# A change to a kernel

A Trainium2 kernel in Tile. Each change is traced through the code before it is run; then its result is given, and at the end why.

## The inputs

From the reference program:

~~~python
kernel_name = 'mk_conv_preact_d2_conv_nchw48_42d280'
~~~

The reference program's inputs, by name, type and shape:

~~~text
x: float32 [1, 48, 256, 256]
L0_conv_w_qkv: float32 [144, 48]
L0_conv_w_dw: float32 [144, 1, 3, 3]
L0_conv_temperature: float32 [8, 1, 1]
L0_conv_w_proj: float32 [48, 48]
L1_conv_Ws: float32 [3, 64, 64]
L1_conv_Hs: float32 [3, 64, 64]
L1_conv_Cs: float32 [3, 48, 48]
~~~

## The kernel

This version passes the check below. Parts that the changes do not touch are left out, as marked.

~~~python
import math
from contextlib import ExitStack
import concourse.bass as bass
import concourse.tile as tile
from concourse import mybir
from concourse._compat import with_exitstack
from concourse.masks import make_identity
F32 = mybir.dt.float32
F32R = mybir.dt.float32r
AF = mybir.ActivationFunctionType
ALU = mybir.AluOpType
AX = mybir.AxisListType
PSUM = bass.MemoryType.PSUM
DRAM = bass.MemoryType.DRAM
C = 48
H = W = 256
HALF = H // 2
P2 = 2 * C
KS = 4
KK = KS * KS
NH = 8
HD = C * KK // NH
NT = (H // KS) * (W // KS)
NBORDER = (H // KS + 2) * (W // KS + 2) - NT
EPS = 1e-5
TMAX = 60.0
CH = 7
CR = 9
HC = 3 * C // NH
NP1 = CH * HC
NZ = NP1 // 3
PX = W // KS
H0 = 2
M0 = H0 * HC
M1 = (NH - H0) * HC
GROUPS = [(0, H0), (H0, NH)]
NOT = 3
TP = 256
T3 = 3
WS = 64
# ... lines 41 to 56 left out
):
    nc = tc.nc
    xc = x.rearrange("b c y x -> (b c) y x")
    oc = out.rearrange("b c y x -> (b c) y x")
    const = ctx.enter_context(tc.tile_pool(name="const", bufs=1))
    dram = ctx.enter_context(tc.tile_pool(name="dram", bufs=1, space=DRAM))
    TR = 2 * CR * KS + (CH - 1) * CR * KS
    CN = CR * PX
    t1 = [dram.tile([(h1 - h0) * HC, TR, W + 2], F32, name=f"t1_{h0}") for h0, h1 in GROUPS]
    qkv = [dram.tile([3, 3, CH, HD, CN + PX], F32, name=f"qkv{h}") for h in range(NH)]
    os_ = dram.tile([NT // TP, C * KK, TP], F32, name="os_")
    x1s = dram.tile([C, H, W], F32, name="x1s")
    ident = const.tile([128, 128], F32, name="ident")
    make_identity(nc, ident)
    ones = const.tile([C, 128], F32, name="ones")
    nc.vector.memset(ones, 1.0)
    tb = const.tile([1, NH], F32, name="tb")
    nc.gpsimd.dma_start(out=tb, in_=temp.rearrange("h a b -> (a b) h"))
    gm = const.tile([P2, P2], F32, name="gm")
    nc.gpsimd.dma_start(out=gm, in_=gmat)
    wq = const.tile([P2, 2 * M0], F32, name="wq")
    nc.vector.memset(wq, 0.0)
    wr = const.tile([64 + C, M1], F32, name="wr")
    wp = const.tile([P2, P2], F32, name="wp")
# ... lines 81 to 90 left out
    dwt = const.tile([NP1, NH, 9], F32, name="dwt")
# ... lines 92 to 96 left out
    nmx = const.tile([128, NH * NT // 128], F32, name="nmx")
    nc.vector.memset(nmx, 0.0)
    mean0 = const.tile([P2, 1], F32, name="mean0")
    rstd0 = const.tile([P2, 1], F32, name="rstd0")
    mean1 = const.tile([P2, 1], F32, name="mean1")
    rstd1 = const.tile([P2, 1], F32, name="rstd1")
    bias = const.tile([128, 2], F32, name="bias")
    same = const.tile([NP1, NP1], F32, name="same")
    nmul = const.tile([NP1, NH], F32, name="nmul")
    nadd = const.tile([NP1, 1], F32, name="nadd")
    nmul3 = const.tile([NP1, NH], F32, name="nmul3")
    def group_stats(st, mean, rstd, pool, pspool, behind=lambda: None):
        mv = pool.tile([P2, 2], F32, name="mv")
        nc.vector.bn_aggr(mv, st.rearrange("p n s -> p (n s)"))
        pm = pspool.tile([P2, 1], F32, name="pm", tag="pstat")
        nc.tensor.matmul(pm, lhsT=gm, rhs=mv[:, 0:1], start=True, stop=True)
        behind()
        nc.vector.tensor_copy(mean, pm)
        d = pool.tile([P2, 1], F32, name="gsd")
        nc.vector.tensor_sub(d, mv[:, 0:1], mean)
        e = pool.tile([P2, 1], F32, name="gse")
        nc.vector.scalar_tensor_tensor(e, d, d, mv[:, 1:2], ALU.mult, ALU.add)
        pv = pspool.tile([P2, 1], F32, name="pv", tag="pstat")
        nc.tensor.matmul(pv, lhsT=gm, rhs=e, start=True, stop=True)
        behind()
        f = pool.tile([P2, 1], F32, name="gsf")
        nc.vector.tensor_scalar_add(f, pv, EPS)
        g = pool.tile([P2, 1], F32, name="gsg")
        nc.scalar.activation(g, f, AF.Sqrt)
        nc.vector.reciprocal(rstd, g)
        return mv, e
    def pointwise(ps, dst, xs, on_vector=False):
        nc.tensor.matmul(ps[: 2 * M0], lhsT=wq, rhs=xs.rearrange("p a b -> p (a b)"), start=True, stop=True)
        src = ps[: 2 * M0].rearrange("p (a b) -> p a b", a=2)
        dst = dst[:, :, 1 : W + 1]
        if on_vector:
            nc.vector.tensor_scalar_add(dst, src, bias[: 2 * M0, 0:1])
        else:
            nc.scalar.activation(dst, src, AF.Identity, bias=bias[: 2 * M0, 0:1])
    def both_halves(t, y, n, base=0):
        return [t[:, base + s * HALF + y : base + s * HALF + y + n, :] for s in range(2)]
    class Strip:
        def __init__(self, j):
            self.j = j
        def load(self):
            self.xs = cv.tile([64 + C, 2, W], F32, name="xs", bufs=3)
            for s, rows in enumerate(both_halves(xc, 2 * self.j, 2)):
                nc.sync.dma_start(out=self.xs[s * 64 : s * 64 + C], in_=rows)
        def run(self, ps):
            self.ot = ots[self.j % len(ots)]
            for s in range(2):
                r = slice(s * 64, s * 64 + C)
                nc.tensor.matmul(
                    ps[:M1, s, :], lhsT=wr[r], rhs=self.xs[r].rearrange("p a b -> p (a b)"), start=True, stop=True
                )
            nc.scalar.activation(
                self.ot[:, :, 1 : W + 1],
                ps[:M1].rearrange("p s (a b) -> p (s a) b", a=2),
                AF.Identity,
                bias=bias[:M1, 1:2],
            )
        def store(self):
            for s, rows in enumerate(both_halves(t1[1], 2 * self.j, 2, base=1)):
                nc.sync.dma_start(out=rows, in_=self.ot[:, 2 * s : 2 * s + 2, :])
    class Depthwise:
        def __init__(self, h, r, pool=None):
            self.h, self.r = h, r
            self.pool, self.bufs = (pool, 4) if pool else (cv, 1)
        def load(self, engs=(nc.sync,)):
            g = [i for i, (h0, h1) in enumerate(GROUPS) if h0 <= self.h < h1][0]
            c0 = (self.h - GROUPS[g][0]) * HC
            self.pad = self.pool.tile([NP1, KS + 2, W + 2], F32, name="pad", bufs=2 * self.bufs)
            rows = t1[g][c0 : c0 + HC, self.r * KS : self.r * KS + CH * CR * KS, :]
            rows = rows.rearrange("(z c) (j y) x -> z j c y x", z=3, j=CH)[:, :, :, : KS + 2, :]
            for z in range(3):
                engs[z % len(engs)].dma_start(out=self.pad[z * NZ : (z + 1) * NZ], in_=rows[z])
        def first(self):
            self.acc = self.pool.tile([NP1, KS, W], F32, name="acc", bufs=2)
            nc.scalar.mul(self.acc, self.pad[:, 0:KS, 0:W], dwt[:, self.h, 0:1])
        def taps_on_tensor(self, diag, ps):
            for i in range(2):
                for tap in range(9):
                    dy, dx = divmod(tap, 3)
                    y = dy + 2 * i
                    nc.tensor.matmul(
                        ps[:, i, :],
                        lhsT=diag[:, tap, :],
                        rhs=self.pad[:, y : y + 2, dx : dx + W],
# ... lines 185 to 188 left out
        def tap(self, tap):
            dy, dx = divmod(tap, 3)
            nc.vector.scalar_tensor_tensor(
                self.acc,
                self.pad[:, dy : dy + KS, dx : dx + W],
                dwt[:, self.h, tap : tap + 1],
                self.acc,
                ALU.mult,
                ALU.add,
            )
        def square(self):
            self.sq = self.pool.tile([NP1, KS, W], F32, name="sq", tag="t4" if self.bufs == 1 else "sq", bufs=self.bufs)
            nc.scalar.activation(self.sq, self.acc, AF.Square)
        def reduce(self):
            self.ss = self.pool.tile([NP1, PX], F32, name="ss", bufs=self.bufs)
            nc.vector.tensor_reduce(self.ss, self.sq.rearrange("p a (x b) -> p x a b", b=KS), AX.XY, ALU.add)
        def norm(self):
            self.pn = one.tile([NP1, PX], F32, name="pn", tag="one")
            nc.tensor.matmul(self.pn, lhsT=same, rhs=self.ss, start=True, stop=True)
        def root(self, on_scalar=False):
            n = self.pool.tile([NP1, PX], F32, name="n", bufs=2)
            nc.vector.tensor_scalar_max(n, self.pn, 1e-24)
            y = self.pool.tile([NP1, PX], F32, name="y", bufs=2)
# ... lines 212 to 220 left out
            z = self.pool.tile([NP1, PX], F32, name="z", bufs=self.bufs)
# ... lines 222 to 230 left out
        def scale(self):
            acc = self.acc.rearrange("p a (x b) -> p a x b", b=KS)
            y = self.y.rearrange("p (u x v) -> p u x v", u=1, v=1).to_broadcast([NP1, KS, PX, KS])
            nc.vector.tensor_tensor(acc, acc, y, ALU.mult)
        def patches(self):
            self.o = self.pool.tile([NP1, KK, PX], F32, name="o", bufs=self.bufs)
            nc.scalar.copy(
                self.o.rearrange("p (a b) x -> p a b x", a=KS), self.acc.rearrange("p a (x b) -> p a b x", b=KS)
            )
        def high(self):
            self.oh = self.pool.tile([NP1, KK, PX], F32R, name="oh", bufs=self.bufs)
            nc.scalar.copy(self.oh, self.o)
        def low(self, eng=nc.vector):
            self.ol = self.pool.tile([NP1, KK, PX], F32R, name="ol", tag="t4", bufs=self.bufs)
            eng.tensor_sub(self.ol, self.o, self.oh.bitcast(F32))
        def store(self, parts=(0, 1, 2), eng=nc.gpsimd):
            px = slice(self.r * PX, (self.r + 1) * PX)
            for i in parts:
                p = slice(2 * NZ, NP1) if i == 2 else slice(0, 2 * NZ)
                eng.dma_start(
                    out=qkv[self.h][i].rearrange("z j (c k) n -> (z j c) k n", k=KK)[p, :, px],
                    in_=(self.o if i == 2 else (self.ol if i else self.oh).bitcast(F32))[p],
                )
    NB = NT // 128
    G = 2
    NM = NT // 512
    def load(to, src, n0, n1, eng=nc.sync):
        n = n0
        while n < n1:
            j = min(n // CN, CH - 1)
            m = min(n1, (j + 1) * CN if j < CH - 1 else NT)
            eng.dma_start(out=to[:, n - n0 : m - n0], in_=src[j, :, n - j * CN : m - j * CN])
            n = m
    def load_keys(kt, h, m, eng=nc.sync):
        col = m * 512, (m + 1) * 512
        k0, k1 = (qkv[h][i, 1] for i in range(2))
        to = kt.bitcast(F32)
        load(to[0:HD, 0, :], k0, *col, eng)
        load(to[HD:128, 0, :], k1[:, 0:32], *col, eng)
        load(to[0:64, 1, :], k1[:, 32:], *col, eng)
        load(to[64:128, 1, :], k1[:, 32:], *col, eng)
    def load_queries(qt, h, g):
        col = g * 256, (g + 1) * 256
        to = qt.bitcast(F32)
        for i in range(2):
            qi = qkv[h][i, 0]
            load(to[0:HD, i, :], qi, *col)
            load(to[HD:128, i, :], qi[:, 0:32], *col)
            load(to[i * 64 : (i + 1) * 64, 2, :], qi[:, 32:], *col)
    def logits(ps, qt, kts, q0, j):
        for i in range(2):
            for r in range(3):
                nc.tensor.matmul(
                    ps[:, i, :],
                    lhsT=qt[:, r, q0 : q0 + 128],
                    rhs=kts[2 * j + i][:, r // 2, :],
                    start=(r == 0),
                    stop=(r == 2),
                )
    def depthwise_all(h):
        rows = [Depthwise(h, r) for r in range(CR + 1)]
        rows[0].load()
        for i, d in enumerate(rows):
            if i < CR:
                rows[i + 1].load()
            d.first()
            for t in range(1, 9):
                d.tap(t)
            for f in (d.square, d.reduce, d.norm, d.root, d.scale, d.patches, d.high, d.low, d.store):
                f()
    def depthwise_first():
        with tc.tile_pool(name="dg", bufs=1) as dg, tc.tile_pool(name="dps", bufs=3, space=PSUM) as dps:
            diag = dg.tile([NP1, 9, NP1], F32, name="diag")
            for t in range(9):
                nc.gpsimd.tensor_scalar_mul(diag[:, t, :], ident[:NP1, :NP1], dwt[:, 0, t : t + 1])
            rows = [Depthwise(0, r, dg) for r in range(CR + 1)]
            on_tensor = [r for r in range(CR + 1) if r % 2 == 0 or r == CR]
            def taps(r):
                if r in on_tensor:
                    rows[r].taps_on_tensor(diag, dps.tile([NP1, 2, 512], F32, name="dps"))
                else:
                    rows[r].first()
                    for t in range(1, 9):
                        rows[r].tap(t)
            for d in rows[:2]:
                d.load((nc.sync, nc.scalar))
            for d in rows[2:6]:
                d.load()
            with tc.manual_schedule(engines={mybir.EngineType.PE}):
                taps(0)
                for i in range(0, CR + 1, 2):
                    if i + 1 not in on_tensor:
                        taps(i + 1)
                    taps(min(i + 2, CR))
                    for d in rows[i + 6 : i + 8]:
                        d.load()
                    for d in rows[i : i + 2]:
                        late = d.r >= CR - 1
                        d.square()
                        d.reduce()
                        d.norm()
                        d.root(on_scalar=True)
                        d.scale()
                        d.patches()
                        d.high()
                        d.store((0,), nc.sync)
                        d.low(nc.vector if late else nc.gpsimd)
                        d.store((1,), nc.sync if late else nc.gpsimd)
                        d.store((2,), nc.gpsimd if late else nc.sync)
    with tc.tile_pool(name="xn", bufs=1) as xnp, tc.tile_pool(name="cst", bufs=1) as cst, tc.tile_pool(
        name="nps", bufs=2, space=PSUM
    ) as nps, tc.tile_pool(name="pw", bufs=4, space=PSUM) as pw:
        zr = cst.tile([128, W + 2], F32, name="zr")
# ... lines 344 to 347 left out
        xr = xnp.tile([P2, HALF, W], F32, name="xr")
        parts = [16] * 7 + [8, 4, 4]
        st0 = cst.tile([P2, HALF * W // 512, 6], F32, name="st0")
# ... lines 351 to 363 left out
        for g, (w, k) in enumerate(((wq, P2), (wr, C))):
            m = w.shape[1]
            pb = nps.tile([128, 1], F32, name="pb0", tag="pstat")
            nc.tensor.matmul(pb[:m], lhsT=w[:k], rhs=mean0[:k], start=True, stop=True)
            nc.vector.tensor_scalar_mul(bias[:m, g : g + 1], pb[:m], -1.0)
        tabs = const.tile([1, 2], F32, name="tabs")
        nc.vector.tensor_reduce(tabs[:, 0:1], tb, AX.X, ALU.max)
        nc.vector.tensor_reduce(tabs[:, 1:2], tb, AX.X, ALU.min, negate=True)
        tlarge = const.tile([1, 1], F32, name="tlarge")
        nc.vector.tensor_reduce(tlarge, tabs, AX.X, ALU.max)
        large = const.tile([1, 1], mybir.dt.int32, name="large")
        nc.vector.tensor_single_scalar(large, tlarge, TMAX, ALU.is_gt)
        pick = cst.tile([2 * CH, NP1], F32, name="pick")
# ... lines 377 to 383 left out
        pk = nps.tile([NP1, NP1], F32, name="pk", bufs=1)
        nc.tensor.matmul(pk, lhsT=pick, rhs=pick, start=True, stop=True)
        nc.vector.tensor_copy(same, pk)
        row = cst.tile([1, NH + 1, NP1], F32, name="row")
# ... lines 388 to 393 left out
        nc.vector.memset(rv[:, :NH, 1], 1.0)
        nc.vector.memset(rv[:, NH, 2], 1.0)
        pr = nps.tile([NP1, NH + 1], F32, name="pr", bufs=1)
        for i in range(NH + 1):
            nc.tensor.matmul(pr[:, i : i + 1], lhsT=row[:, i, :], rhs=ones[0:1, 0:1], start=True, stop=True)
        nc.vector.tensor_copy(nmul, pr[:, :NH])
        nc.vector.tensor_copy(nadd, pr[:, NH : NH + 1])
        nc.vector.tensor_scalar_mul(nmul3, nmul, 0.375)
        OR = 8
        for y in range(0, HALF, OR):
            ot = xnp.tile([2 * M0, OR, W + 2], F32, name="ot0", bufs=4)
            nc.gpsimd.memset(ot[:, :, 0:1], 0.0)
            nc.gpsimd.memset(ot[:, :, W + 1 : W + 2], 0.0)
            for i in range(0, OR, 2):
                ps = pw.tile([128, 512], F32, name="pw")
                pointwise(ps, ot[:, i : i + 2, :], xr[:, y + i : y + i + 2, :], on_vector=(i // 2 % 2 == 1))
            for s, rows in enumerate(both_halves(t1[0], y, OR, base=1)):
                nc.sync.dma_start(out=rows, in_=ot[s * M0 : (s + 1) * M0])
    attention = ExitStack()
    convolution = ExitStack()
    cv = convolution.enter_context(tc.tile_pool(name="cv", bufs=1, side="right"))
    NX = 3
    one = attention.enter_context(tc.tile_pool(name="one", bufs=2, space=PSUM))
    ots = [cv.tile([M1, 4, W + 2], F32, name=f"ot{i}") for i in range(NOT)]
    for t in ots:
        nc.gpsimd.memset(t[:, :, 0:1], 0.0)
        nc.gpsimd.memset(t[:, :, W + 1 : W + 2], 0.0)
    depthwise_first()
    with tc.If(nc.values_load(large) > 0):
        with tc.tile_pool(name="sps", bufs=2, space=PSUM) as sps:
            for j in range(HALF // 2):
                w = Strip(j)
                w.load()
                w.run(sps.tile([128, 2, 512], F32, name="sps"))
                w.store()
        for h in range(1, NH):
            depthwise_all(h)
        with tc.tile_pool(name="mk", bufs=NM) as mk, tc.tile_pool(name="mq", bufs=2) as mq, tc.tile_pool(
            name="mps", bufs=2, space=PSUM
        ) as mps:
            for h in range(NH):
                kts = []
                for m in range(NM):
                    kt = mk.tile([128, 2, 512], F32R, name="mkt")
                    load_keys(kt, h, m)
                    kts.append(kt)
                for nb in range(NB):
                    if nb % 2 == 0:
                        qt = mq.tile([128, 3, 256], F32R, name="mqt")
                        load_queries(qt, h, nb // 2)
                    mx = mq.tile([128, 4], F32, name="mx")
                    for j in range(4):
                        ps = mps.tile([128, 2, 512], F32, name="mps")
                        logits(ps, qt, kts, nb % 2 * 128, j)
                        cut = mq.tile([128, 1024], F32, name="cut")
                        nc.vector.tensor_scalar(
                            cut, ps.rearrange("p a b -> p (a b)"), 1.0, 0.0, ALU.mult, ALU.max, accum_out=mx[:, j : j + 1]
                        )
                    b = h * NB + nb
                    nc.vector.tensor_reduce(nmx[:, b : b + 1], mx, AX.X, ALU.max, negate=True)
    with tc.tile_pool(name="ahead", bufs=2) as ah, tc.tile_pool(name="ae", bufs=3) as ae, tc.tile_pool(
        name="asm", bufs=6
    ) as asm, tc.tile_pool(name="ao", bufs=1) as ao, tc.tile_pool(name="big", bufs=3, space=PSUM) as big:
        NK = 4
        NS = 3
        RP = TP // PX * KS
        NG = NB // G
        keys, queries, values, oaccs = {}, {}, {}, {}
        def load_key(h, m, eng=nc.sync):
            keys[h, m] = ah.tile([128, 2, 512], F32R, name="kt", bufs=14)
            load_keys(keys[h, m], h, m, eng)
        def load_query(h, g):
            queries[h, g] = ah.tile([128, 3, 256], F32R, name="qt", bufs=2)
            load_queries(queries[h, g], h, g)
        def load_value(h, m):
            vt = ah.tile([HD, 4 * 128], F32, name="vt")
            load(vt, qkv[h][2, 2], m * 512, (m + 1) * 512)
            values[h, m] = vt
        def turn(h, m):
            ps = one.tile([128, 4, HD], F32, name="pst", tag="one")
            for i in range(4):
                nc.tensor.transpose(ps[:, i, :], values[h, m][:, i * 128 : (i + 1) * 128], ident[:HD, :HD])
            vT = ah.tile([128, 4, HD], F32, name="vT", bufs=9)
            nc.scalar.copy(vT, ps)
            values[h, m] = vT
        border = ao.tile([128, 1], F32, name="border")
        nc.vector.memset(border, math.log(NBORDER))
        def scores(h, nb, behind=None):
            b = h * NB + nb
            e = ae.tile([128, NT], F32, name="e")
            zs = asm.tile([128, 5], F32, name="zs")
            nc.scalar.activation(zs[:, 4:5], nmx[:, b : b + 1], AF.Exp, bias=border)
            kts = [keys[h, m] for m in range(NM)]
            for j in range(4):
                ps = big.tile([128, 2, 512], F32, name="big")
                logits(ps, queries[h, nb // 2], kts, nb % 2 * 128, j)
                nc.scalar.activation(
                    e[:, j * 1024 : (j + 1) * 1024],
                    ps.rearrange("p a b -> p (a b)"),
                    AF.Exp,
                    bias=nmx[:, b : b + 1],
                    accum_out=zs[:, j : j + 1],
                )
                if j == 0 and behind:
                    behind()
            return h, nb, e, zs
        def normalised(h, nb, e, zs):
            zt = asm.tile([128, 1], F32, name="zt")
            nc.vector.tensor_reduce(zt, zs, AX.X, ALU.add)
            rz = asm.tile([128, 1], F32, name="rz")
            nc.vector.reciprocal(rz, zt)
            vn = asm.tile([128, HD], F32, name="vn")
            nc.vector.tensor_scalar_mul(vn, values[h, nb // 4][:, nb % 4, :], rz)
            return e, vn
        def parts_of(slot):
            q, j = divmod(slot, NS)
            return q * (NS + 1) + j, q * (NS + 1) + NS, j
        def weigh(h, g, blocks, pair):
            ps = big.tile([128, 2, 512], F32, name="big")
# ... lines 513 to 524 left out
            if g == 0:
                oaccs[h, pair] = ao.tile([128, 2, 512], F32, name="oacc", bufs=4)
                nc.vector.tensor_copy(oaccs[h, pair], ps)
                return
            old = oaccs[h, pair]
            if h == NH - 1 and g == NG - 1 and pair == 2:
                oaccs[h, pair] = pe.tile([128, 2, 512], F32, name="last")
            nc.vector.tensor_add(oaccs[h, pair], ps, old)
        def store(h, pair):
            T = 512 // TP
            for u in range(2):
                m, last, j = parts_of(2 * pair + u)
                for p0, p1, n, c in ((0, HD, m, 0), (HD, 128, last, j * 32)):
                    rows = os_[n * T : (n + 1) * T, h * HD + c : h * HD + c + p1 - p0, :]
                    nc.gpsimd.dma_start(
                        out=rows.rearrange("t c n -> c t n"),
                        in_=oaccs[h, pair][p0:p1, u, :].rearrange("c (t n) -> c t n", t=T),
                    )
        load_query(0, 0)
        for m in range(NM):
            load_key(0, m, (nc.scalar, nc.sync, nc.gpsimd)[m % 3])
        for m in range(2):
            load_value(0, m)
            turn(0, m)
        strips = [[Strip(s)] if s < HALF // 2 else [] for s in range(NH * NG * NK + 2)]
        for s in range(2):
            for w in strips[s]:
                w.load()
        with tc.manual_schedule():
            load_query(0, 1)
            block = scores(0, 0)
            for h in range(NH):
                more = h + 1 < NH
                rows = {r: Depthwise(h + 1, r) for r in range(CR + 1)} if more else {}
                for g in range(NG):
                    p, d, n = rows.get(g - 2), rows.get(g - 1), rows.get(g)
                    if not more and g == 0:
                        convolution.close()
                        early = ExitStack()
                        pe = early.enter_context(tc.tile_pool(name="pe", bufs=1, side="right"))
                        xts = [pe.tile([P2, RP, W], F32, name=f"xt{t}") for t in range(NX)]
                    if h == 0 and 0 < g <= 6:
                        load_value(0, g + 1)
                    if more and CR + 2 <= g < CR + 6:
                        for m in range(2):
                            load_value(h + 1, (g - CR - 2) * 2 + m)
                    if more and CR + 3 <= g < CR + 6:
                        for m in range(2):
                            load_key(h + 1, (g - CR - 3) * 2 + m)
                    blocks = [normalised(*block)]
                    block = scores(h, g * G + 1, p and p.norm)
                    if p:
                        p.root()
                    if more and g == NG - 1:
                        load_key(h + 1, 6)
                        load_key(h + 1, 7, nc.gpsimd)
                    if g + 2 < NG:
                        load_query(h, g + 2)
                    elif more:
                        load_query(h + 1, g + 2 - NG)
                    if p:
                        p.scale()
# ... lines 587 to 589 left out
                    second = block
                    if g + 1 < NG:
                        block = scores(h, (g + 1) * G)
                    elif more:
                        block = scores(h + 1, 0)
                    blocks.append(normalised(*second))
                    if d:
                        for t in range(4, 9):
                            d.tap(t)
                    if g == 0 and rows:
                        rows[0].load()
                    if h == 0 and 0 < g <= 6:
                        turn(0, g + 1)
                    if more and CR + 2 <= g < CR + 6:
                        for m in range(2):
                            turn(h + 1, (g - CR - 2) * 2 + m)
                    if p:
                        p.patches()
                        p.store((2,))
                        p.high()
                    if d:
# ... lines 611 to 613 left out
                    for k in range(NK):
                        s = (h * NG + g) * NK + k
                        if k < 3:
                            weigh(h, g, blocks, k)
                            if g == NG - 1:
                                store(h, k)
                        if k == 0 and d:
                            d.reduce()
                        if k == 0 and p:
                            p.low(nc.gpsimd)
                            p.store((0, 1))
                        if s % 2:
                            for w in strips[s - 1] + strips[s]:
                                w.run(big.tile([128, 2, 512], F32, name="big"))
                            for w in strips[s + 1] + strips[s + 2]:
                                w.load()
                        elif s:
                            for w in strips[s - 2] + strips[s - 1]:
                                w.store()
                        if k == 2 and g + 1 in rows:
                            rows[g + 1].load()
                        if not more and 0 < g <= 2 * NX and k in (1, 3):
                            i = (g - 1) * 2 + k // 2
                            t, y = i // 4, i % 4 * (RP // 4)
                            for half in range(2):
                                y0 = half * HALF + t * RP + y
                                nc.sync.dma_start(
                                    out=xts[t][half * C : (half + 1) * C, y : y + RP // 4, :],
                                    in_=xc[:, y0 : y0 + RP // 4, :],
                                )
    attention.close()
    l1c = ctx.enter_context(tc.tile_pool(name="l1c", bufs=1))
    NP = TP
    lx = ctx.enter_context(tc.tile_pool(name="lx", bufs=1))
    HW = WS // 2
    PR = 8
    NPC = HW // PR
    CK = C + 1
    units = [(yw, xh) for yw in range(H // WS) for xh in range(2)]
    pieces = [lx.tile([64 + CK, PR, W], F32, name=f"lxq{i}") for i in range(NPC + 1)]
    for t in pieces:
        nc.vector.memset(t, 1.0)
    def piece(yw, i):
        return pieces[(yw * NPC + i) % len(pieces)]
    def load_piece(yw, i, s, y, n, eng):
        y0 = yw * WS + s * HW + i * PR + y
        eng.dma_start(out=piece(yw, i)[s * 64 : s * 64 + C, y : y + n, :], in_=x1s[:, y0 : y0 + n, :])
    with tc.tile_pool(name="pj", bufs=3) as pj, tc.tile_pool(name="pjs", bufs=1) as pjs, tc.tile_pool(
        name="pps", bufs=3, space=PSUM
    ) as pps, tc.tile_pool(name="pp1", bufs=1, space=PSUM) as pp1:
        st1 = pjs.tile([P2, HALF * W // 512, 6], F32, name="st1")
        ov = os_.rearrange("t (c k) n -> t c k n", k=KK)
        for t in range(HALF // RP):
            ot = pj.tile([P2, KK, NP], F32, name="pot")
            xt = xts[t] if t < NX else pj.tile([P2, RP, W], F32, name="pxt")
# ... lines 669 to 675 left out
            R = RP // np
            for part in range(np):
# ... lines 678 to 680 left out
                for ki in range(KS):
                    ps = pps.tile([P2, KS, n], F32, name="pps")
# ... lines 683 to 698 left out
                for s in range(2):
                    y0 = s * HALF + t * RP + ys.start
                    nc.gpsimd.dma_start(out=x1s[:, y0 : y0 + R, :], in_=xt[s * C : (s + 1) * C, ys])
        for i in range(len(pieces)):
            for s in range(2):
                load_piece(*divmod(i, NPC), s, 0, PR, nc.sync)
        csn = l1c.tile([64 + CK, T3 * C], F32, name="csn")
        nc.gpsimd.memset(csn, 0.0)
        for s in range(2):
            nc.scalar.dma_start(
                out=csn[s * 64 : s * 64 + C].rearrange("c (t d) -> c t d", t=T3), in_=Cs.rearrange("t c d -> c t d")
            )
        at = pjs.tile([C, 64 + CK], F32, name="at")
        nc.gpsimd.memset(at, 0.0)
        for o in (C, 64 + C):
            nc.gpsimd.memset(at[:, o : o + 1], 1.0)
        gm2 = pjs.tile([P2, 64 + CK], F32, name="gm2")
        nc.vector.memset(gm2, 0.0)
        for o in (0, 64):
            nc.vector.tensor_copy(gm2[:, o : o + C], gm[:, 0:C])
        busy = pps.tile([P2, KS, 128], F32, name="pps")
        def occupy(n):
            for _ in range(n):
                nc.tensor.matmul(busy[:, 0:2, :], lhsT=ident[:, :P2], rhs=nmx, start=True, stop=True)
        with tc.manual_schedule(engines={mybir.EngineType.PE}):
            occupy(7)
            mv1, e1 = group_stats(st1, mean1, rstd1, pjs, pp1, lambda: occupy(1))
            pc1 = pp1.tile([64 + CK, 1], F32, name="pc1", tag="pstat")
            nc.tensor.matmul(pc1, lhsT=gm2, rhs=e1, start=True, stop=True)
            occupy(1)
            rstd2 = pjs.tile([64 + CK, 1], F32, name="rstd2")
            nc.vector.tensor_scalar_add(rstd2, pc1, EPS)
            nc.scalar.activation(rstd2, rstd2, AF.Sqrt)
            nc.vector.reciprocal(rstd2, rstd2)
            nc.vector.tensor_scalar_mul(csn, csn, rstd2)
            mcol = pjs.tile([C, 64 + CK], F32, name="mcol")
            nc.vector.tensor_scalar_mul(mcol, at, mean1[0:C])
            pb1 = pp1.tile([64 + CK, T3 * C], F32, name="pb1")
            nc.tensor.matmul(pb1, lhsT=mcol, rhs=csn[0:C], start=True, stop=True)
            occupy(1)
            nc.vector.tensor_sub(csn, csn, pb1)
    early.close()
    with tc.tile_pool(name="lz", bufs=2) as lz, tc.tile_pool(name="lr", bufs=6) as lr, tc.tile_pool(name="ly", bufs=2) as ly, tc.tile_pool(name="ps1", bufs=2, space=PSUM) as ps1, tc.tile_pool(
        name="ps2", bufs=1, space=PSUM
    ) as ps2, tc.tile_pool(name="ps3", bufs=1, space=PSUM) as ps3:
        wsb = lz.tile([128, T3, WS], F32, name="wsb", bufs=1)
        hsb = lz.tile([128, T3, WS], F32, name="hsb", bufs=1)
        for s in range(2):
            r = slice(s * WS, (s + 1) * WS)
            nc.scalar.dma_start(out=wsb[r], in_=Ws.rearrange("t w v -> w t v"))
            nc.scalar.dma_start(out=hsb[r], in_=Hs.rearrange("t h g -> h t g"))
        NQ = 3
        NU = len(units)
        rts, zts, parts = {}, {}, {}
        def load_rows(yw, q, s, c, n, eng):
            if (yw, q) not in rts:
                rts[yw, q] = lr.tile([128, 8, W], F32, name="lrt")
            c0 = s * 24 + q * 8 + c
            eng.dma_start(
                out=rts[yw, q][s * WS : (s + 1) * WS, c : c + n, :],
                in_=x1s[c0 : c0 + n, yw * WS : (yw + 1) * WS, :].rearrange("c y x -> y c x"),
            )
        loads = []
        def rows_later(yw, q):
            if yw < H // WS:
                for s in range(2):
                    for c in (0, 4):
                        loads.append(lambda s=s, c=c: load_rows(yw, q, s, c, 4, nc.scalar))
        def piece_later(n):
            yw, i = divmod(n, NPC)
            if yw < H // WS:
                for s in range(2):
                    for y in range(0, PR, PR // 2):
                        loads.append(lambda s=s, y=y: load_piece(yw, i, s, y, PR // 2, nc.scalar))
        def begin_load():
            if loads:
                loads.pop(0)()
        def over_c(u):
            yw, xh = units[u]
            zt = zts[u] = lz.tile([128, T3 * C, WS], F32, name="lzt")
            zv = zt.rearrange("p k (s y) -> p s y k", s=2)
            for p in range(NPC):
                xq = piece(yw, p)
                for g, (y0, n) in enumerate(((0, 3), (3, 3), (6, 2))):
                    pa = ps1.tile([128, 2, 512], F32, name="pa")
                    for i in range(n):
                        for s in range(2):
                            r = slice(s * 64, s * 64 + CK)
                            nc.tensor.matmul(
                                pa[:, s, i * T3 * C : (i + 1) * T3 * C],
                                lhsT=xq[r, y0 + i, xh * 128 : (xh + 1) * 128],
                                rhs=csn[r],
                                start=True,
                                stop=True,
                            )
                    y = p * PR + y0
                    to, src = zv[:, :, y : y + n, :], pa[:, :, : n * T3 * C].rearrange("p s (y k) -> p s y k", y=n)
                    if (p * 3 + g) % (4 if u else 2) == 1:
                        nc.scalar.copy(to, src)
                    else:
                        nc.vector.tensor_copy(to, src)
                    if xh and g == 2:
                        piece_later(yw * NPC + p + len(pieces))
                    yield
        def over_w(u, q, t):
            end = u == NU - 1
            pb = (ps1 if end else ps2).tile([128, 2, 512], F32, name="pb2", tag="pa" if end else "pb2")
            for n in range(8):
                b, i = divmod(n, 4)
                for s in range(2):
                    for w in range(2):
                        r = slice(w * WS, (w + 1) * WS)
                        nc.tensor.matmul(
                            pb[s * WS : (s + 1) * WS, w, n * WS : (n + 1) * WS],
                            lhsT=zts[u][r, t * C + b * 24 + q * 8 + s * 4 + i, :],
                            rhs=wsb[r, t, :],
                            start=True,
                            stop=True,
                        )
            (nc.vector.tensor_copy if end and t == 1 else nc.scalar.copy)(
                parts[u, q][:, t, :].rearrange("p (n w x) -> p w n x", w=2, x=WS),
                pb.rearrange("p w (n x) -> p w n x", x=WS),
            )
        def over_h(u, q):
            pc = ps3.tile([128, 2, 512], F32, name="pc")
            for t in range(T3):
                for b in range(2):
                    for s in range(2):
                        r = slice(s * WS, (s + 1) * WS)
                        nc.tensor.matmul(
                            pc[b * WS : (b + 1) * WS, s, :],
                            lhsT=hsb[r, t, :],
                            rhs=parts[u, q][r, t, b * 512 : (b + 1) * 512],
                            start=(t == 0),
                            stop=(t == T3 - 1),
                        )
            residual(u, q, pc)
        def residual(u, q, pc):
# ... lines 837 to 845 left out
            for s in range(2):
                c0 = s * 24 + q * 8
                nc.gpsimd.dma_start(
                    out=oc[c0 : c0 + 8, yw * WS : (yw + 1) * WS, cols].rearrange("c y x -> y c x"),
                    in_=rt[s * WS : (s + 1) * WS, :, cols],
                )
        with tc.manual_schedule():
            for s in range(2):
                load_rows(0, 0, s, 0, 8, nc.sync)
            for q in range(1, NQ):
                rows_later(0, q)
            for _ in over_c(0):
                pass
            late = None
            for u in range(NU):
                yw, xh = units[u]
                ahead = over_c(u + 1) if u + 1 < NU else iter(())
                for q in range(NQ):
                    if xh == 1:
                        rows_later(yw + 1, q)
                    parts[u, q] = ly.tile([128, T3, 1024], F32, name="lyt")
                    for t in range(T3):
                        over_w(u, q, t)
                        begin_load()
                        if t < 2:
                            for _ in range(2):
                                next(ahead, None)
                                begin_load()
                        elif late:
                            over_h(*late)
                    late = u, q
            over_h(*late)
def kernel(**inputs):
    import numpy as _np
    import concourse.bacc as _bacc
    from concourse.bass_utils import run_bass_kernel_spmd as _run
    chan = _np.arange(P2) % C
    half = _np.arange(P2) // C
    gmat = (chan[:, None] // 3 == chan[None, :] // 3).astype(_np.float32) / _np.float32(6)
    hmat = (
        (half[:, None] == half[None, :]) & (chan[:, None] // 6 == chan[None, :] // 6)
    ).astype(_np.float32)
    chead = (chan[:, None] // 6 == _np.arange(NH)[None, :]).astype(_np.float32)
    given = [
        ("x", _np.asarray(inputs["x"])),
# ... lines 891 to 903 left out
    for name, a in given:
        a = _np.ascontiguousarray(a)
        arrays[f"in_{name}_dram"] = a
        args.append(nc.dram_tensor(f"in_{name}_dram", a.shape, mybir.dt.from_np(a.dtype), kind="ExternalInput").ap())
    args.append(nc.dram_tensor("out_0_dram", (1, C, H, W), F32, kind="ExternalOutput").ap())
# ... lines 909 to 913 left out
~~~

## The check

Each version is built for the chip and then run in the instruction-level simulator with its race detector on. The run must end, and the outputs must be finite and agree with the reference within bounds. A version can fail by a data race, a semaphore race, a deadlock, NaN or inf, wrong values, a read of memory that it has not written, or a refusal by the build. The simulator fills memory that was never written with NaN and refuses most reads of bytes that still belong to an earlier tile. Tile gives a tile its slot at its first write; tiles of one tag take their slots in the order in which the code first writes them, while other ready work may be reordered; a deadlock over slots is found when the kernel is built. The race detector takes semaphore waits and drains, with what follows from them, as order. Queue order serves between TensorE's matmuls and transposes, except in the row-tile case below; on another engine it does not order a compute instruction's write after an earlier compute instruction's read, whatever the distance. It also counts as data races, when nothing orders them, two engines on one PSUM bank and 32-partition quadrant, reads included; two matmuls from different row tiles of one tiling mode into one bank and quadrant; and two Pool instructions in which different Q7 cores both read or both write the same 16 partitions, the cores being counted from each operand's start partition. A wait on an engine's compute instruction covers its earlier compute instructions. Most reads of SBUF or PSUM bytes last written under another tensor's name are refused, padding included.

## Change 1, to the kernel above

~~~diff
--- before.py
+++ after.py
@@ -34,7 +34,8 @@
 M0 = H0 * HC
 M1 = (NH - H0) * HC
 GROUPS = [(0, H0), (H0, NH)]
-NOT = 3
+NOT = 2
+SR = 4
 TP = 256
 T3 = 3
 WS = 64
@@ -139,25 +140,31 @@
         def __init__(self, j):
             self.j = j
         def load(self):
-            self.xs = cv.tile([64 + C, 2, W], F32, name="xs", bufs=3)
-            for s, rows in enumerate(both_halves(xc, 2 * self.j, 2)):
+            self.xs = cv.tile([64 + C, SR, W], F32, name="xs", bufs=2)
+            for s, rows in enumerate(both_halves(xc, SR * self.j, SR)):
                 nc.sync.dma_start(out=self.xs[s * 64 : s * 64 + C], in_=rows)
-        def run(self, ps):
+        def run(self, pool):
             self.ot = ots[self.j % len(ots)]
-            for s in range(2):
-                r = slice(s * 64, s * 64 + C)
-                nc.tensor.matmul(
-                    ps[:M1, s, :], lhsT=wr[r], rhs=self.xs[r].rearrange("p a b -> p (a b)"), start=True, stop=True
+            for i in range(0, SR, 2):
+                ps = pool.tile([128, 2, 512], F32, name="big")
+                for s in range(2):
+                    r = slice(s * 64, s * 64 + C)
+                    nc.tensor.matmul(
+                        ps[:M1, s, :],
+                        lhsT=wr[r],
+                        rhs=self.xs[r, i : i + 2, :].rearrange("p a b -> p (a b)"),
+                        start=True,
+                        stop=True,
+                    )
+                nc.scalar.activation(
+                    self.ot[:, :, i : i + 2, 1 : W + 1],
+                    ps[:M1].rearrange("p s (a b) -> p s a b", a=2),
+                    AF.Identity,
+                    bias=bias[:M1, 1:2],
                 )
-            nc.scalar.activation(
-                self.ot[:, :, 1 : W + 1],
-                ps[:M1].rearrange("p s (a b) -> p (s a) b", a=2),
-                AF.Identity,
-                bias=bias[:M1, 1:2],
-            )
         def store(self):
-            for s, rows in enumerate(both_halves(t1[1], 2 * self.j, 2, base=1)):
-                nc.sync.dma_start(out=rows, in_=self.ot[:, 2 * s : 2 * s + 2, :])
+            for s, rows in enumerate(both_halves(t1[1], SR * self.j, SR, base=1)):
+                nc.gpsimd.dma_start(out=rows, in_=self.ot[:, s])
     class Depthwise:
         def __init__(self, h, r, pool=None):
             self.h, self.r = h, r
@@ -414,17 +421,17 @@
     cv = convolution.enter_context(tc.tile_pool(name="cv", bufs=1, side="right"))
     NX = 3
     one = attention.enter_context(tc.tile_pool(name="one", bufs=2, space=PSUM))
-    ots = [cv.tile([M1, 4, W + 2], F32, name=f"ot{i}") for i in range(NOT)]
+    ots = [cv.tile([M1, 2, SR, W + 2], F32, name=f"ot{i}") for i in range(NOT)]
     for t in ots:
-        nc.gpsimd.memset(t[:, :, 0:1], 0.0)
-        nc.gpsimd.memset(t[:, :, W + 1 : W + 2], 0.0)
+        nc.gpsimd.memset(t[:, :, :, 0:1], 0.0)
+        nc.gpsimd.memset(t[:, :, :, W + 1 : W + 2], 0.0)
     depthwise_first()
     with tc.If(nc.values_load(large) > 0):
         with tc.tile_pool(name="sps", bufs=2, space=PSUM) as sps:
-            for j in range(HALF // 2):
+            for j in range(HALF // SR):
                 w = Strip(j)
                 w.load()
-                w.run(sps.tile([128, 2, 512], F32, name="sps"))
+                w.run(sps)
                 w.store()
         for h in range(1, NH):
             depthwise_all(h)
@@ -456,6 +463,7 @@
     ) as asm, tc.tile_pool(name="ao", bufs=1) as ao, tc.tile_pool(name="big", bufs=3, space=PSUM) as big:
         NK = 4
         NS = 3
+        LOADS = (1, 2, 4, 5, 7, 8)
         RP = TP // PX * KS
         NG = NB // G
         keys, queries, values, oaccs = {}, {}, {}, {}
@@ -473,7 +481,7 @@
             ps = one.tile([128, 4, HD], F32, name="pst", tag="one")
             for i in range(4):
                 nc.tensor.transpose(ps[:, i, :], values[h, m][:, i * 128 : (i + 1) * 128], ident[:HD, :HD])
-            vT = ah.tile([128, 4, HD], F32, name="vT", bufs=9)
+            vT = ah.tile([128, 4, HD], F32, name="vT", bufs=8)
             nc.scalar.copy(vT, ps)
             values[h, m] = vT
         border = ao.tile([128, 1], F32, name="border")
@@ -546,10 +554,8 @@
         for m in range(2):
             load_value(0, m)
             turn(0, m)
-        strips = [[Strip(s)] if s < HALF // 2 else [] for s in range(NH * NG * NK + 2)]
-        for s in range(2):
-            for w in strips[s]:
-                w.load()
+        strips = [Strip(j) for j in range(HALF // SR)]
+        strips[0].load()
         with tc.manual_schedule():
             load_query(0, 1)
             block = scores(0, 0)
@@ -563,11 +569,13 @@
                         early = ExitStack()
                         pe = early.enter_context(tc.tile_pool(name="pe", bufs=1, side="right"))
                         xts = [pe.tile([P2, RP, W], F32, name=f"xt{t}") for t in range(NX)]
-                    if h == 0 and 0 < g <= 6:
-                        load_value(0, g + 1)
+                    if h == 0 and g in LOADS:
+                        load_value(0, 2 + LOADS.index(g))
                     if more and CR + 2 <= g < CR + 6:
-                        for m in range(2):
+                        for m in range(2 if g < CR + 5 else 1):
                             load_value(h + 1, (g - CR - 2) * 2 + m)
+                    if h > 0 and g == 1:
+                        load_value(h, NM - 1)
                     if more and CR + 3 <= g < CR + 6:
                         for m in range(2):
                             load_key(h + 1, (g - CR - 3) * 2 + m)
@@ -598,11 +606,13 @@
                             d.tap(t)
                     if g == 0 and rows:
                         rows[0].load()
-                    if h == 0 and 0 < g <= 6:
-                        turn(0, g + 1)
+                    if h == 0 and g - 2 in LOADS:
+                        turn(0, 2 + LOADS.index(g - 2))
                     if more and CR + 2 <= g < CR + 6:
-                        for m in range(2):
+                        for m in range(2 if g < CR + 5 else 1):
                             turn(h + 1, (g - CR - 2) * 2 + m)
+                    if h > 0 and g == 2:
+                        turn(h, NM - 1)
                     if p:
                         p.patches()
                         p.store((2,))
@@ -622,14 +632,12 @@
                         if k == 0 and p:
                             p.low(nc.gpsimd)
                             p.store((0, 1))
-                        if s % 2:
-                            for w in strips[s - 1] + strips[s]:
-                                w.run(big.tile([128, 2, 512], F32, name="big"))
-                            for w in strips[s + 1] + strips[s + 2]:
-                                w.load()
-                        elif s:
-                            for w in strips[s - 2] + strips[s - 1]:
-                                w.store()
+                        if s % 2 and s // 2 < len(strips):
+                            strips[s // 2].run(big)
+                            if s // 2 + 1 < len(strips):
+                                strips[s // 2 + 1].load()
+                        elif s % 2 == 0 and 0 < s // 2 <= len(strips):
+                            strips[s // 2 - 1].store()
                         if k == 2 and g + 1 in rows:
                             rows[g + 1].load()
                         if not more and 0 < g <= 2 * NX and k in (1, 3):
@@ -717,15 +725,20 @@
         for o in (0, 64):
             nc.vector.tensor_copy(gm2[:, o : o + C], gm[:, 0:C])
         busy = pps.tile([P2, KS, 128], F32, name="pps")
-        def occupy(n):
-            for _ in range(n):
-                nc.tensor.matmul(busy[:, 0:2, :], lhsT=ident[:, :P2], rhs=nmx, start=True, stop=True)
+        def occupy(rhs):
+            n = rhs.free_size()
+            nc.tensor.matmul(
+                busy.rearrange("p k n -> p (k n)")[:, :n], lhsT=ident[: rhs.shape[0], :P2], rhs=rhs, start=True, stop=True
+            )
         with tc.manual_schedule(engines={mybir.EngineType.PE}):
-            occupy(7)
-            mv1, e1 = group_stats(st1, mean1, rstd1, pjs, pp1, lambda: occupy(1))
+            for ki in range(0, KS, 2):
+                occupy(xt[:, ys.start + ki : ys.stop : KS, :])
+            for i in range(0, 4, 2):
+                occupy(st1[:, : HALF * W // 512 - 3 + i, :])
+            mv1, e1 = group_stats(st1, mean1, rstd1, pjs, pp1, lambda: occupy(nmx))
             pc1 = pp1.tile([64 + CK, 1], F32, name="pc1", tag="pstat")
             nc.tensor.matmul(pc1, lhsT=gm2, rhs=e1, start=True, stop=True)
-            occupy(1)
+            occupy(nmx)
             rstd2 = pjs.tile([64 + CK, 1], F32, name="rstd2")
             nc.vector.tensor_scalar_add(rstd2, pc1, EPS)
             nc.scalar.activation(rstd2, rstd2, AF.Sqrt)
@@ -735,7 +748,7 @@
             nc.vector.tensor_scalar_mul(mcol, at, mean1[0:C])
             pb1 = pp1.tile([64 + CK, T3 * C], F32, name="pb1")
             nc.tensor.matmul(pb1, lhsT=mcol, rhs=csn[0:C], start=True, stop=True)
-            occupy(1)
+            occupy(nmx)
             nc.vector.tensor_sub(csn, csn, pb1)
     early.close()
     with tc.tile_pool(name="lz", bufs=2) as lz, tc.tile_pool(name="lr", bufs=6) as lr, tc.tile_pool(name="ly", bufs=2) as ly, tc.tile_pool(name="ps1", bufs=2, space=PSUM) as ps1, tc.tile_pool(
@@ -759,19 +772,23 @@
                 in_=x1s[c0 : c0 + n, yw * WS : (yw + 1) * WS, :].rearrange("c y x -> y c x"),
             )
         loads = []
+        turns = dram.tile([1, 256], F32, name="turns")
+        taken = []
         def rows_later(yw, q):
             if yw < H // WS:
                 for s in range(2):
                     for c in (0, 4):
-                        loads.append(lambda s=s, c=c: load_rows(yw, q, s, c, 4, nc.scalar))
+                        loads.append(lambda s=s, c=c: load_rows(yw, q, s, c, 4, nc.sync))
         def piece_later(n):
             yw, i = divmod(n, NPC)
             if yw < H // WS:
                 for s in range(2):
                     for y in range(0, PR, PR // 2):
-                        loads.append(lambda s=s, y=y: load_piece(yw, i, s, y, PR // 2, nc.scalar))
-        def begin_load():
-            if loads:
+                        loads.append(lambda s=s, y=y: load_piece(yw, i, s, y, PR // 2, nc.sync))
+        def begin_load(behind):
+            if loads and behind is not None:
+                n = len(taken)
+                taken.append(nc.sync.dma_start(out=turns[:, n : n + 1], in_=behind))
                 loads.pop(0)()
         def over_c(u):
             yw, xh = units[u]
@@ -793,13 +810,11 @@
                             )
                     y = p * PR + y0
                     to, src = zv[:, :, y : y + n, :], pa[:, :, : n * T3 * C].rearrange("p s (y k) -> p s y k", y=n)
-                    if (p * 3 + g) % (4 if u else 2) == 1:
-                        nc.scalar.copy(to, src)
-                    else:
-                        nc.vector.tensor_copy(to, src)
+                    copy = nc.scalar.copy if (p * 3 + g) % (4 if u else 2) == 1 else nc.vector.tensor_copy
+                    copy(to.rearrange("p s y k -> p s k y"), src.rearrange("p s y k -> p s k y"))
                     if xh and g == 2:
                         piece_later(yw * NPC + p + len(pieces))
-                    yield
+                    yield zt[0:1, 0, y : y + 1]
         def over_w(u, q, t):
             end = u == NU - 1
             pb = (ps1 if end else ps2).tile([128, 2, 512], F32, name="pb2", tag="pa" if end else "pb2")
@@ -866,11 +881,10 @@
                     parts[u, q] = ly.tile([128, T3, 1024], F32, name="lyt")
                     for t in range(T3):
                         over_w(u, q, t)
-                        begin_load()
+                        begin_load(parts[u, q][0:1, t, 0:1])
                         if t < 2:
                             for _ in range(2):
-                                next(ahead, None)
-                                begin_load()
+                                begin_load(next(ahead, None))
                         elif late:
                             over_h(*late)
                     late = u, q
~~~

### Trace

1. Diff order.
 - Constants: `NOT` 3→2, `SR = 4`.
 - `Strip`: tag `xs` becomes [112,4,256] with 2 bufs. `run` takes a pool and draws two `big` PSUM tiles, and `store` moves to gpsimd.
 - `ots`: [108,2,4,258], with the memsets reshaped. The `If` branch uses 32 strips and passes `sps`.
 - `LOADS`, and `vT` 9→8 bufs. The value load and turn schedule moves, and value 7 is deferred to the next head.
 - Strip schedule: one strip per odd `s`, stored at the next even `s`.
 - `occupy(rhs)`: new moving operands `xt` and `st1` beside `nmx`, all into `busy`.
 - `begin_load(behind)`: a 4-byte DMA into the new DRAM tile `turns`. Loads move to the sync queue.
 - `over_c`: the evacuating copies are permuted, and the generator yields a slice of `zt`.

2. Strip shapes. `both_halves(xc, SR * self.j, SR)` ends at 4·31+4 = 128 rows per half, giving [48,4,256] into `xs[0:48]` and `xs[64:112]`. Partitions 48–63 are unwritten, but `r` never reads them. For i=0 and i=2 each matmul reads 2·256 = 512 columns and writes `ps[:108, s, :]`. So row tile 0 goes to one bank and row tile 64 to the other. The activation has [108,2,2,256] on both sides. The store moves `ot[:, s]`, [108,4,258], to t1 rows 1+128s+4j onwards, and columns 0 and 257 are zeroed by the memsets. All bytes are covered.

3. Strip schedule. s=1 runs strip 0 and loads strip 1; s=2 stores 0; s=3 runs 1; s=5 runs 2 into `ots[0]`, already stored at s=2. s=63 runs 31 with no further load, and s=64 (h=1, g=0, k=0) has 0<32<=32 and stores 31. Could head 2's depthwise read t1[1] too early? At h=1, g=0 `rows[0].load()` precedes that store, but it reads rows 36z to 36z+5: 108–113, 144–149, 216–221 and so on. Strip 31 writes 125–128 and 253–256. Row r=4 reads 124–129, and r=9 reads 252–257; both are loaded later in program order, where Tile tracks the dependency. The suspicion does not hold.

4. Slots in `xs` and `big`. `xs` has two slots: run j frees one before load j+2. `big` has 3 slots of two banks, and each tile in `run` is released by its own activation, as two strips per odd `s` already required. In the `If`, the tag is `big` inside `sps` with 2 slots. Every wait is on something earlier in the written order, so no cycle forms.

5. Values in head 0. NM=8, NG=16, and value m is needed from g=2m. Loads of m=2..7 come at g=1,2,4,5,7,8 and turns at g=3,4,6,7,9,10; needs are g=4,6,8,10,12,14. All are turned before use. `vt` has 2 slots: load m=4 (g=4) needs m=2 turned (g=3); m=5 (g=5) needs m=3 (g=4); m=6 (g=7) needs m=4 (g=6); m=7 (g=8) needs m=5 (g=7). All hold.

6. Does `vT` with 8 bufs stall for ever at the head change? Head 0 fills all 8. At g=11 new values 0,1 take slots of old 0,1; g=12 gives 2,3; g=13 gives 4,5. Old 5 was last read by `normalised(*second)` of nb=23 at g=11. At g=14 only m=6 is turned, into old 6, last read at g=13. Value 7 turns at g=2 of the next head, into old 7's slot, last read at g=15. It is needed at g=14. The loop condition `h > 0 and g == 1` includes the last head, so no KeyError arises. Its v data, including r=9, was stored at g=11 of the previous head. The turn's `one` tile at g=2 comes after `p.root()` read `pn`, and there are two slots.

7. Space. `xs` gains 2048 B, `ots` 16512−12384 = 4128 B, and `vT` loses 768 B: net +5408 B. Attention phase, visible bytes: cv about 59.6 K (xs 8192, pad 12384, acc 8192, t4/o/oh 12288, small about 2048, ots 16512). Ahead is 73728, `e` 49152, asm about 1.7 K, ao about 16.4 K, const about 4.7 K. The sum is about 205.4 K against about 212,800, leaving over 7 KB. `depthwise_first` comes to about 195 K. In the last head `pe` needs 53248, less than what `cv` frees. The exact total is not formed here, and the part counted fits.

8. `occupy`. `busy` is 512 fp32, one bank. `nmx` gives 256 columns at K=128. `st1[:, :61]` and `[:, :63]` give 366 and 378 columns at K=96, and `bn_aggr` needs all 64 groups written anyway. For `xt[:, ys.start + ki : ys.stop : KS, :]` the count is R/4·256, which needs R ≤ 8. `np` is among the left-out lines; `busy`'s [P2,KS,128], in the tag of `[P2, KS, n]`, is consistent with R=8 and 512 columns. `xt` is the last `pxt`, in the still open `pj`, fully loaded and then stored to x1s. A 2-D output with a 3-D moving operand already occurs in `taps_on_tensor`. All writes to `busy` are TensorE with K above 64 from row 0, so queue order serves; nothing reads `busy`. `free_size()` on a tile is an unseen builder matter.

9. `begin_load` markers. Is `behind` written? `parts[u,q][0:1, t, 0:1]` follows the copy in `over_w`, which fills all 1024 columns. `zt[0:1, 0, y:y+1]` is k=0, s=0, column y=p·8+y0, written by the copy just before the `yield`. Shapes are [1,1] on both sides. Loads number 8+36 rows and 11·4 pieces, so 88 markers in 256 columns, each a distinct element, never read.

10. Do skipped pops lose a load? `next(ahead, None)` gives None only when exhausted: 12 nexts meet 12 yields for u=0..6, so only u=7 differs. The queue gets its last 12 rows at u=5 and pieces 13–15 during u=4; 21 pops per unit empty it before u=7. Before that the pops fall where they did. No load is lost.

11. Queue cycle on sync: a marker waits for an earlier copy, the load after it for earlier matmuls on that piece or an earlier residual's `lrt` slot. The marker's read also holds `lzt` and `lyt` slots, but only until an earlier-written DMA ends. Order is backward everywhere, and Tile adds waits for the slot reuse.

12. Permuted copies: destination strides s 32, k 64, y 1; source s 512, k 1, y 144. Three free dims, the same element pairing, fp32, and two banks of one tile as before.

13. Weighing: no printed line gives a fault. The riskiest new access is the `xt` operand in `occupy`, whose width hangs on an unseen `np`; `busy`'s own shape supports 512 columns. The riskiest reuse, `vT` at 8 slots, closes on `range(2 if g < CR + 5 else 1)`. The forecast is that the version should pass.

Verdict before the run: it passes the check (chance of passing: 86 in 100).

### Result

The version passed the check. It also gave the right result on a Trainium2 chip.

## Why change 1 passed

A near version deadlocked:

~~~text
DeadlockException: Deadlock detected!
Tile vT_19104 (needed by I-19105, InstTensorCopy from kernel.py::485) is waiting for a slot of tag 'vT' (without tag= or offset=, a tile's tag is its name) of pool 'ahead' (bufs=8); all of that tag's slots are held by vT_18256, vT_18472, vT_18479, vT_18684, vT_18691, vT_18891, vT_18898, vT_19097.
Tile kt_19227 (needed by I-19228, InstDMACopy from kernel.py::269) is waiting for a slot of tag 'kt' (without tag= or offset=, a tile's tag is its name) of pool 'ahead' (bufs=14); all of that tag's slots are held by kt_15873, kt_15878, kt_15887, kt_15896, kt_15905, kt_15914, kt_15923, kt_15932, kt_18576, kt_18581, kt_18779, kt_18788, kt_18985, kt_18994.
[cut]
~~~

From that version to this one:

~~~diff
--- before.py
+++ after.py
@@ -573,6 +573,8 @@
                         load_value(0, 2 + LOADS.index(g))
                     if more and CR + 2 <= g < CR + 6:
-                        for m in range(2):
+                        for m in range(2 if g < CR + 5 else 1):
                             load_value(h + 1, (g - CR - 2) * 2 + m)
+                    if h > 0 and g == 1:
+                        load_value(h, NM - 1)
                     if more and CR + 3 <= g < CR + 6:
                         for m in range(2):
@@ -608,6 +610,8 @@
                         turn(0, 2 + LOADS.index(g - 2))
                     if more and CR + 2 <= g < CR + 6:
-                        for m in range(2):
+                        for m in range(2 if g < CR + 5 else 1):
                             turn(h + 1, (g - CR - 2) * 2 + m)
+                    if h > 0 and g == 2:
+                        turn(h, NM - 1)
                     if p:
                         p.patches()
~~~

The tightest place is tag `vT`, cut from 9 to 8 slots while a head has NM = 8 value tiles. Once head h holds all eight, each turn for head h+1 must take a slot whose old value has had its last read.

At g=14 (`g < CR + 5` false, since CR + 5 = 14) `range(2 if g < CR + 5 else 1)` turns only m=6. The reads of `values[h, nb // 4]` by then: `normalised` has run for blocks 0 to 29, so old value 6 (blocks 24 to 27) finished at g=13, but old value 7 (blocks 28 to 31) is still needed at g=15. Value 7 of the next head is loaded at `h > 0 and g == 1` and turned at `g == 2`, well before its first use at g=14.

The near version had `range(2)`, so at g=14 it also turned m=7. That needs a slot while old value 7 is live and seven new ones (0 to 6) hold the rest: the message lists exactly eight holders of `vT`, and `vT_19104` waiting. The scheduled order puts that turn before the g=15 reads that would free the slot. The `kt_19227` wait is likely a consequence. The rule comes from the message: a tag's tiles wait for one of its `bufs` slots.

The trace in hindsight. Step 6 decided it: it found that "At g=14 only m=6 is turned, into old 6", and that old 7 is read until g=15. The near version's message confirms that this is the binding slot.

Step 7 has a slip: HD = 48·16/8 = 96, so a `vT` tile takes 4·96·4 = 1536 B per partition, not 768. The cut to 8 slots saves 1536 B, the net gain is 4640 B, and `ahead` comes to 79872 B, not 73728. The stated spare of over 7 KB thus shrinks to under 1.5 KB, and the `vn` tiles, of 384 B each, take more of it.

Steps 7 and 8 left three things open: the exact space total, `np`, which stands in a left-out line, and the builder's handling of `free_size()`. The pass settles all three for the build and simulator; the chip run also gave the right result.

To carry over. When a tag's `bufs` is cut to exactly the number of tiles one loop pass keeps live, walk the hand-over between passes and check, for each new tile, that the old tile's last read is written before the new tile's first write.
